# A change to a kernel

A Trainium2 kernel in raw Bass. Each change is traced through the code before it is run; then its result is given, and at the end why.

## The inputs

From the reference program:

~~~python
kernel_name = 'mk_conv_preact_d1_conv_nchw256_r2_446599'
~~~

The reference program's inputs, by name, type and shape:

~~~text
x: float32 [8, 128, 32, 32]
L0_conv_wih_d: float32 [384, 128]
L0_conv_whh_d: float32 [384, 128]
L0_conv_cw_d: float32 [128, 128, 3]
L0_conv_cb_d: float32 [128]
L0_conv_wih_u: float32 [384, 128]
L0_conv_whh_u: float32 [384, 128]
L0_conv_cw_u: float32 [128, 128, 3]
L0_conv_cb_u: float32 [128]
L0_conv_wih_l: float32 [384, 128]
L0_conv_whh_l: float32 [384, 128]
L0_conv_cw_l: float32 [128, 128, 3]
L0_conv_cb_l: float32 [128]
L0_conv_wih_r: float32 [384, 128]
L0_conv_whh_r: float32 [384, 128]
L0_conv_cw_r: float32 [128, 128, 3]
L0_conv_cb_r: float32 [128]
L0_conv_w_comb: float32 [128, 512]
L0_conv_b_comb: float32 [128]
~~~

## The kernel

This version passes the check below. Parts that the changes do not touch are left out, as marked.

~~~python
import concourse.bass as bass
import concourse.mybir as mybir
B, C, H, W = 8, 128, 32, 32
GROUPS = 32
GROUP_C = C // GROUPS
LINE = W
STEPS = H
COLS = B * LINE
PAD = LINE + 2
SPACE = H * W
DIRS = 3
GATES = 3
TAPS = 3
DIR_BLOCKS = 2 * GATES + TAPS
BLOCKS = DIRS + DIRS * DIR_BLOCKS
SETS = 2 * DIRS + 1
EPS = 1e-5
ACT_SCALE = 512.0
W_TOP = 2.0 ** 14
LEAST_SUM = 2.0 ** -100
HI, LO = 0, 1
COMB = DIRS
OUT_COLS = 512
CHUNK_ROWS = OUT_COLS // W
# ... lines 25 to 41 stand in the diff
    ALU, ACT = mybir.AluOpType, mybir.ActivationFunctionType
    with ExitStack() as ctx:
        def sb(name, shape, dt):
            return ctx.enter_context(nc.sbuf_tensor(name, shape, dt))
        def sem(name):
            return ctx.enter_context(nc.semaphore(name))
        def per_dir(name):
            return [sem(f"{name}_{k}") for k in range(DIRS)]
        ctx_store = [sb(f"ctx_store_{k}", [C, 2, STEPS, B, PAD], f16) for k in range(DIRS)]
        x_rows = sb("x_rows", [C, 2, H, B, W], f16)
        x_col = sb("x_col", [C, 2, B, H], f16)
        x32 = sb("x32", [C, B, H, W], f32)
        w_parts = sb("w_parts", [C, 2, BLOCKS, C], f16)
        rz = [sb(f"rz_{k}", [C, 2, COLS], f32) for k in range(DIRS)]
        npre = [sb(f"npre_{k}", [C, COLS], f32) for k in range(DIRS)]
        nval = [sb(f"nval_{k}", [C, COLS], f32) for k in range(DIRS)]
        hval = [sb(f"hval_{k}", [C, COLS], f32) for k in range(DIRS)]
        context = [sb(f"context_{k}", [C, B, PAD], f32) for k in range(DIRS)]
# ... lines 60 to 89 stand in the diff
            return ctx.enter_context(nc.psum_tensor(name, [C, 512], f32))
        rz_bank = [bank(f"rz_bank_{k}") for k in range(DIRS)]
        n_bank = [bank(f"n_bank_{k}") for k in range(DIRS)]
# ... lines 93 to 99 stand in the diff
        pool_built = sem("pool_built")
# ... lines 101 to 106 stand in the diff
        var_avg = sem("var_avg")
        var_eps = sem("var_eps")
        pow_done = sem("pow_done")
        x_factor = sem("x_factor")
# ... lines 111 to 125 stand in the diff
        n_ready = per_dir("n_ready")
        conv_ready = per_dir("conv_ready")
        sig_done = per_dir("sig_done")
        rh_done = per_dir("rh_done")
# ... lines 130 to 138 left out
        y_ready = sem("y_ready")
        y_rows_summed = sem("y_rows_summed")
        x_biased = sem("x_biased")
        y_summed = sem("y_summed")
        y_stored = sem("y_stored")
        def line(k, step):
            return step if k == 0 else step * -1 + (STEPS - 1)
        def lagged(t, j, lag):
            return (j - lag) % DIRS, t + (j - lag) // DIRS
        def exists(step, last=STEPS - 1):
            return not isinstance(step, int) or 0 <= step <= last
# ... lines 150 to 159 stand in the diff
                for j in range(DIRS):
                    block(t, j)
        def ahead(eng, *operands):
            for x in operands:
                if isinstance(x, int):
                    continue
                if isinstance(x, bass.AP):
                    eng.lower_ap(x)
                else:
                    eng.compute_val(x)
        def context_lines(k, s, part):
            return ctx_store[k][:, part, line(k, s), :, :].rearrange("p b l -> p (b l)")
# ... lines 172 to 199 stand in the diff
                sp.dma_start(out_d[b, :, part * CHUNK_ROWS:(part + 1) * CHUNK_ROWS, :]
                             .rearrange("c h w -> c (h w)"), y_sb[:, c, :]) \
                    .then_inc(y_stored, 16)
            sp.wait_ge(y_stored, 16 * B * CHUNKS_B)
        @block.gpsimd
        def _(pool):
            nc.gpsimd.memset(minus_half[:], -0.5)
            nc.gpsimd.memset(group_avg[:], 1.0 / GROUP_C).then_inc(pool_built, 1)
            groups = group_avg[:].rearrange("p (g c) -> p g c", g=GROUPS)
            pool.wait_ge(pool_built, 1)
            nc.gpsimd.affine_select(out=groups, in_=groups, compare_op=ALU.is_ge, fill=0.0, base=0,
                                    pattern=[[-GROUP_C, GROUPS], [0, GROUP_C]],
                                    channel_multiplier=1).then_inc(pool_built, 1)
            pool.wait_ge(pool_built, 2)
# ... lines 214 to 309 stand in the diff
                                     ACT.Copy).then_inc(x_col_done, 1)
            def gates(k, s):
                act.wait_ge(rz_ready[k], s + 1)
                nc.scalar.activation(rz[k][:].rearrange("p g c -> p (g c)"), rz_bank[k][:],
                                     ACT.Sigmoid, scale=gate_scale(k)).then_inc(sig_done[k], 1)
            def new_value(k, s):
                if is_first(s):
                    act.wait_ge(n_ready[k], 1)
                    nc.scalar.activation(nval[k][:], n_bank[k][:, 0:COLS], ACT.Tanh,
                                         scale=gate_scale(k)).then_inc(n_done[k], 1)
# ... lines 320 to 322 left out
            def hidden(k, s):
                act.wait_ge(conv_ready[k], s + 1)
                nc.scalar.activation(hval[k][:], conv_bank[k % 2][:, 0:COLS], ACT.Tanh,
                                     bias=biases[:, k:k + 1], scale=conv_scale(k)).then_inc(h_done[k], 1)
            def context_hi(k, s):
                act.wait_ge(ctx_done[k], s + 1)
                nc.scalar.activation(context_lines(k, s, HI), context[k][:].rearrange("p b l -> p (b l)"),
                                     ACT.Copy, scale=ACT_SCALE).then_inc(ctx_hi_done[k], 1)
            def hidden_hi(k, s):
                act.wait_ge(h_done[k], s + 1)
                nc.scalar.activation(h_parts[k][:, HI, :], hval[k][:], ACT.Copy, scale=ACT_SCALE) \
                    .then_inc(h_hi_done[k], 1)
            def steps(t, j):
                now, nxt, before = lagged(t, j, 0), lagged(t, j, -1), lagged(t, j, 1)
                starting = is_first(t)
                if exists(now[1]):
                    ahead(act, now[1], now[1] + 1, line(*now) * (B * PAD))
                    new_value(*now)
                if exists(before[1], STEPS - 2) and not starting:
# ... lines 342 to 364 stand in the diff
        def _(dve):
            chained = [0]
            def chain(instruction):
# ... lines 368 to 373 stand in the diff
                    rows = slice(i * CHUNK_ROWS, (i + 1) * CHUNK_ROWS)
# ... lines 375 to 460 stand in the diff
                zh, z = rz[k][:, 0, :], rz[k][:, 1, :]
                dve.wait_ge(n_done[k], s + 1)
                if is_first(s):
                    dve.wait_ge(sig_done[k], 1)
                nc.vector.scalar_tensor_tensor(nval[k][:], z, 1.0, nval[k][:], ALU.subtract,
                                               ALU.mult).then_inc(zn_done[k], 1)
                dve.wait_ge(zn_done[k], s + 1)
                if is_first(s):
                    nc.vector.tensor_scalar(context[k][:, :, 1:1 + LINE], lines(nval[k][:]), -1.0, None,
                                            ALU.mult).then_inc(ctx_done[k], 1)
                else:
                    nc.vector.tensor_tensor(out=context[k][:, :, 1:1 + LINE], in0=lines(zh),
                                            in1=lines(nval[k][:]), op=ALU.subtract).then_inc(ctx_done[k], 1)
            def reset_hidden(k, s):
                dve.wait_ge(sig_done[k], s + 1)
                dve.wait_ge(n_ready[k], s + 1)
                nc.vector.scalar_tensor_tensor(npre[k][:], n_bank[k][:, COLS:2 * COLS], gate_scale(k),
                                               rz[k][:, 0, :], ALU.mult, ALU.mult).then_inc(rh_done[k], 1)
            def context_lo(k, s):
                dve.wait_ge(ctx_hi_done[k], s + 1)
                nc.vector.scalar_tensor_tensor(
                    context_lines(k, s, LO), context[k][:].rearrange("p b l -> p (b l)"), ACT_SCALE,
                    context_lines(k, s, HI), ALU.mult, ALU.subtract).then_inc(ctx_lo_done[k], 1)
            def tanh_argument(k, s):
                dve.wait_ge(rh_done[k], s)
                nc.vector.scalar_tensor_tensor(npre[k][:], n_bank[k][:, 0:COLS], gate_scale(k),
                                               npre[k][:], ALU.mult, ALU.add).then_inc(npre_done[k], 1)
            def hidden_lo(k, s):
                dve.wait_ge(h_hi_done[k], s + 1)
                nc.vector.scalar_tensor_tensor(h_parts[k][:, LO, :], hval[k][:], ACT_SCALE,
                                               h_parts[k][:, HI, :], ALU.mult,
                                               ALU.subtract).then_inc(h_lo_done[k], 1)
            def z_times_h(k):
                nc.vector.tensor_tensor(out=rz[k][:, 0, :], in0=rz[k][:, 1, :], in1=hval[k][:], op=ALU.mult)
            def steps(t, j):
                now, nxt, before = lagged(t, j, 0), lagged(t, j, -1), lagged(t, j, 1)
                if exists(now[1]):
                    ahead(dve, now[1] + 1, context_lines(*now, HI), context_lines(*now, LO))
                    blend(*now)
# ... lines 500 to 507 stand in the diff
                if exists(before[1], STEPS - 2):
                    hidden_lo(*before)
                if exists(nxt[1]) and not is_first(nxt[1]):
                    z_times_h(nxt[0])
            dve.wait_ge(sides_zero, DIRS)
            blocks(dve, steps)
            for c in range(B * CHUNKS_B):
# ... lines 515 to 537 stand in the diff
                if hi_or_lo == HI:
                    last = nc.tensor.matmul(out, w_block(LO, k, n), parts(HI), start=False, stop=False,
                                            skip_group_check=True)
                return last
            def input_products(k, s):
                first = is_first(s)
                def x_parts(part):
                    store = x_col if k == 2 else x_rows[:, :, line(k, s), :, :]
                    return store[:, part, :, :].rearrange("p b l -> p (b l)")
                ahead(pe, s, x_parts(HI), x_parts(LO))
                if k == 2:
                    pe.wait_ge(x_col_done, s + 1)
                if not first:
                    pe.wait_ge(sig_done[k], s)
                for gate in range(2):
                    out = rz_bank[k][:, gate * COLS:(gate + 1) * COLS]
                    passes(out, k, gate, x_parts, HI, start=gate == 0)
                    last = passes(out, k, gate, x_parts, LO, stop=first and gate == 1)
                if first:
                    last.then_inc(rz_ready[k], 1)
                elif isinstance(s, int) and s == 1:
# ... lines 559 to 579 left out
            def convolution(k, s):
# ... lines 581 to 589 left out
                for part in (HI, LO):
                    if part == LO:
                        pe.wait_ge(ctx_lo_done[k], s + 1)
                    for tap in range(TAPS):
                        last = passes(out, k, 2 * GATES + tap,
                                      lambda p: tap_lines(p, tap), part,
                                      start=part == HI and tap == 0, stop=tap == TAPS - 1)
                last.then_inc(conv_ready[k], 1)
            def chunk_part(c, k):
                b, part = divmod(c, CHUNKS_B)
                rows = slice(part * CHUNK_ROWS, (part + 1) * CHUNK_ROWS)
                out = y_bank[c % RING][:].rearrange("p (h w) -> p h w", h=CHUNK_ROWS)
                def ctx_part(p):
                    return ctx_store[k][:, p, rows, b, 1:1 + LINE]
                nc.tensor.matmul(out, w_parts[:, HI, k, :], ctx_part(HI), start=k == 0, stop=False,
                                 skip_group_check=True)
                nc.tensor.matmul(out, w_parts[:, LO, k, :], ctx_part(HI), start=False, stop=False,
                                 skip_group_check=True)
                return nc.tensor.matmul(out, w_parts[:, HI, k, :], ctx_part(LO), start=False,
                                        stop=k == 1, skip_group_check=True)
            def chunk_columns(c):
                b, part = divmod(c, CHUNKS_B)
                out = y_col_bank[c % RING][:].rearrange("p (w h) -> p w h", w=W)
                def ctx_part(p):
                    return ctx_store[2][:, p, :, b, 1 + part * CHUNK_ROWS:1 + (part + 1) * CHUNK_ROWS]
                nc.tensor.matmul(out, w_parts[:, HI, 2, :], ctx_part(HI), start=True, stop=False,
                                 skip_group_check=True)
                nc.tensor.matmul(out, w_parts[:, LO, 2, :], ctx_part(HI), start=False, stop=False,
                                 skip_group_check=True)
                return nc.tensor.matmul(out, w_parts[:, HI, 2, :], ctx_part(LO), start=False, stop=True,
# ... lines 620 to 649 stand in the diff
            for c in (2, 3):
                chunk_part(c, 0)
            pe.wait_ge(ctx_lo_done[1], STEPS)
            for c in range(RING):
                chunk_part(c, 1)
            pe.wait_ge(ctx_lo_done[2], STEPS)
            for c in range(RING):
                chunk_columns(c).then_inc(y_ready, 1)
            for c in range(RING, B * CHUNKS_B):
                pe.wait_ge(y_summed, c - RING + 1)
                for k in range(DIRS - 1):
                    chunk_part(c, k)
                chunk_columns(c).then_inc(y_ready, 1)
def _weight_sets():
    sets = []
# ... lines 665 to 672 stand in the diff
    import concourse.bacc as bacc
    from concourse.bass_utils import run_bass_kernel_spmd
    blocks = [np.asarray(inputs["L0_conv_w_comb"]).T.reshape(DIRS + 1, C, C)[:DIRS]
              .transpose(1, 0, 2).reshape(C, DIRS * C)]
    for d in ("d", "u", "r"):
        blocks.append(np.asarray(inputs[f"L0_conv_wih_{d}"]).T)
        blocks.append(np.asarray(inputs[f"L0_conv_whh_{d}"]).T)
        blocks.append(np.asarray(inputs[f"L0_conv_cw_{d}"]).transpose(1, 2, 0).reshape(C, TAPS * C))
# ... lines 681 to 688 left out
    aps = [nc.dram_tensor(f"{n}_dram", a.shape, mybir.dt.from_np(a.dtype), kind="ExternalInput").ap()
           for n, a in arrays.items()]
    out = nc.dram_tensor("out_dram", (B, C, H, W), mybir.dt.float32, kind="ExternalOutput").ap()
    build(nc, *aps, out)
    return run_bass_kernel_spmd(nc, [{f"{n}_dram": a for n, a in arrays.items()}], core_ids=[0]).results[0]["out_dram"]
~~~

## The check

Each version is built for the chip and then run in the instruction-level simulator with its race detector on. The run must end, and the outputs must be finite and agree with the reference within bounds. A version can fail by a data race, a semaphore race, a deadlock, NaN or inf, wrong values, a read of memory that it has not written, or a refusal by the build. The simulator fills memory that was never written with NaN and refuses most reads of bytes that still belong to an earlier tile. The race detector takes semaphore waits and drains, with what follows from them, as order. Queue order serves between TensorE's matmuls and transposes, except in the row-tile case below; on another engine it does not order a compute instruction's write after an earlier compute instruction's read, whatever the distance. It also counts as data races, when nothing orders them, two engines on one PSUM bank and 32-partition quadrant, reads included; two matmuls from different row tiles of one tiling mode into one bank and quadrant; and two Pool instructions in which different Q7 cores both read or both write the same 16 partitions, the cores being counted from each operand's start partition. A wait on an engine's compute instruction covers its earlier compute instructions. Most reads of SBUF or PSUM bytes last written under another tensor's name are refused, padding included.

## Change 1, to the kernel above

~~~diff
--- before.py
+++ after.py
@@ -25,17 +25,46 @@
 CHUNKS_B = SPACE // OUT_COLS
 RING = 4
 COMB_SET = SETS - 1
-BATCHES = ((0, 3), (3, 7), (7, 8))
-ACT_IMAGES = (0, 1, 3)
-DVE_IMAGES = (2, 4, 5, 6, 7)
-POOL_IMAGES = 2
-EDGE = 4
-LAST_COLS = 2
-WHOLE_IMAGES = 3
-REST_HI_IN_BLOCK = {(0, 0): (4,), (0, 1): (5, 6), (0, 2): (7,)}
-REST_LO_AHEAD = 3
-REST_LO_IN_BLOCK = {(0, 0): (3,), (0, 1): (4, 5), (0, 2): (6,), (1, 0): (7,)}
-WARM_PRODUCTS = 8
+ACT_IMAGES = (2, 5)
+ACT_NORMED = (5, 6, 7)
+SET_GROUPS = ((0, 2), (2, SETS))
+UNROLLED = 11
+FRONT_WARM, CHAIN_WARM, LAST_WARM = 12, 4, 6
+class Cells:
+    def __init__(self, rows, cols=(0, W)):
+        self.rows, self.cols = slice(*rows), slice(*cols)
+        self.shape = rows[1] - rows[0], cols[1] - cols[0]
+FIRST_ROWS, LAST_ROWS = Cells((0, 2)), Cells((H - 2, H))
+LAST_COLS = Cells((2, H - 2), (W - 4, W))
+SPLIT_IN_BLOCK = {
+    (0, 0): LAST_COLS,
+    (1, 0): Cells((2, 4), (0, W - 4)),
+    (1, 1): Cells((H - 4, H - 2), (0, W - 4)),
+    (1, 2): Cells((4, 6), (0, W - 4)),
+    (2, 0): Cells((8, H - 8), (W - 8, W - 4)),
+    (2, 1): Cells((H - 6, H - 4), (0, W - 4)),
+    (2, 2): Cells((6, 8), (0, W - 4)),
+    (3, 0): Cells((H - 8, H - 6), (0, W - 4)),
+    (4, 0): Cells((8, 10), (0, W - 8)),
+    (4, 2): Cells((H - 10, H - 8), (0, W - 8)),
+    (5, 1): Cells((12, H - 12), (W - 12, W - 8)),
+    (6, 0): Cells((10, 12), (0, W - 8)),
+    (6, 2): Cells((H - 12, H - 10), (0, W - 8)),
+    (7, 2): Cells((12, 14), (0, W - 12)),
+    (8, 1): Cells((14, 16), (0, W - 12)),
+    (9, 0): Cells((16, 18), (0, W - 12)),
+    (9, 2): Cells((18, 20), (0, W - 12)),
+}
+SPLIT_BLOCKS = sorted(SPLIT_IN_BLOCK)
+WAIT_SPLITS = ((0, 0), (1, 2), (2, 0), (3, 2), (4, 0), (7, 2), (8, 0), (10, 1))
+SPLITS = 2 + len(SPLIT_BLOCKS)
+def splits_before(t, j):
+    return 2 + sum(block < (t, j) for block in SPLIT_BLOCKS)
+UNITS = ("in 0", "rec 0", "conv 0", "in 1", "in 2", "conv 1", "rec 1", "conv 2", "rec 2", "comb")
+UNIT_IN_BLOCK = {(0, 0): "in 2", (0, 1): "conv 1", (0, 2): "rec 1", (1, 0): "conv 2", (1, 1): "rec 2",
+                 (3, 1): "comb"}
+CORE_ON_ACT = {(0, 1): (5,), (0, 2): (6,), (1, 0): (7,)}
+CORE_ON_DVE = {(0, 1): (0, 1), (0, 2): (2, 3), (1, 0): (4,)}
 def build(nc, x_d, w_d, bias_d, out_d):
     from contextlib import ExitStack
     f32, f16, i32 = mybir.dt.float32, mybir.dt.float16, mybir.dt.int32
@@ -60,30 +89,32 @@
         h_parts = [sb(f"h_parts_{k}", [C, 2, COLS], f16) for k in range(DIRS)]
         biases = sb("biases", [C, DIRS + 1], f32)
         abs_sum = sb("abs_sum", [C, SETS], f32)
-        allsum = sb("allsum", [C, SETS], f32)
         pow2 = sb("pow2", [C, SETS], f32)
         w_scale = sb("w_scale", [C, SETS], f32)
         descale = sb("descale", [C, SETS], f32)
         first_sigmoid = sb("first_sigmoid", [C, 1], f32)
         group_avg = sb("group_avg", [C, C], f32)
+        unit_diag = sb("unit_diag", [C, C], f32)
+        ones = sb("ones", [SETS, C], f32)
+        peak = [sb(f"peak_{n}", [SETS, 1], f32) for n in range(2)]
+        peak_diag = [sb(f"peak_diag_{n}", [SETS, SETS], f32) for n in range(2)]
+        image_sum = sb("image_sum", [C, len(ACT_IMAGES)], f32)
+        minus_mean = sb("minus_mean", [C, len(ACT_IMAGES)], f32)
+        square_sum = sb("square_sum", [C, len(ACT_IMAGES)], f32)
         stats = sb("stats", [C, B, CHUNKS_B, 6], f32)
         meanvar = sb("meanvar", [C, B, 2], f32)
         gmean = sb("gmean", [C, B], f32)
         dev = sb("dev", [C, B], f32)
         gvar = sb("gvar", [C, B], f32)
         minus_half = sb("minus_half", [C, B], f32)
-        inv_std = sb("inv_std", [C, B], f32)
         x_scale = sb("x_scale", [C, B], f32)
         x_shift = sb("x_shift", [C, B], f32)
-        def two_images(k, part):
-            lines = slice(STEPS // 2, STEPS) if k == 0 else slice(0, STEPS // 2)
-            return ctx_store[k][:, part, lines, :, :].rearrange("p t b l -> p (t b l)")[:, 0:4 * SPACE] \
-                .bitcast(f32).rearrange("p (i h w) -> p i h w", i=2, h=H)
-        x_norm = [two_images(k, part)[:, i, :, :] for k in (0, 2) for part in range(2) for i in range(2)]
         w32 = ctx_store[1][:].rearrange("p a t b l -> p (a t b l)")[:, 0:2 * BLOCKS * C] \
             .bitcast(f32).rearrange("p (n c) -> p n c", n=BLOCKS)
-        magnitudes = ctx_store[2][:].rearrange("p a t b l -> p (a t b l)")[:, 0:2 * BLOCKS * C] \
-            .bitcast(f32).rearrange("p (n c) -> p n c", n=BLOCKS)
+        unused = ctx_store[2][:].rearrange("p a t b l -> p (a t b l)")
+        magnitudes = unused[:, 0:2 * BLOCKS * C].bitcast(f32).rearrange("p (n c) -> p n c", n=BLOCKS)
+        summed = unused[:, 2 * BLOCKS * C:2 * BLOCKS * C + 4 * SPACE * len(ACT_IMAGES)].bitcast(f32) \
+            .rearrange("p (i h w) -> p i h w", i=2 * len(ACT_IMAGES), h=H)
         y_sb = x_rows[:].rearrange("p a h b w -> p (a h b w)").bitcast(f32) \
             .rearrange("p (n s) -> p n s", n=B * CHUNKS_B)
         def bank(name):
@@ -93,7 +124,8 @@
         conv_bank = [bank(f"conv_bank_{i}") for i in range(2)]
         y_bank = [rz_bank[0], n_bank[0], rz_bank[1], n_bank[1]]
         y_col_bank = [conv_bank[0], conv_bank[1], rz_bank[2], n_bank[2]]
-        avg_bank = [conv_bank[0], conv_bank[1], n_bank[2]]
+        peak_bank = [conv_bank[0], n_bank[2]]
+        avg_bank = conv_bank[1]
         w_loaded = [sem(f"w_loaded_{k}") for k in range(DIRS + 1)]
         bias_loaded = sem("bias_loaded")
         x_loaded = [sem(f"x_loaded_{b}") for b in range(B)]
@@ -101,6 +133,8 @@
         sides_zero = sem("sides_zero")
         stats_done = sem("stats_done")
         aggr_done = sem("aggr_done")
+        act_stats = sem("act_stats")
+        act_moments = sem("act_moments")
         mean_avg = sem("mean_avg")
         dve_chain = sem("dve_chain")
         spread_done = sem("spread_done")
@@ -111,15 +145,13 @@
         x_normed = sem("x_normed")
         x_normed_act = sem("x_normed_act")
         x_hi_done = sem("x_hi_done")
-        x_lo_pool = sem("x_lo_pool")
-        x_lo_dve = sem("x_lo_dve")
-        rest_hi_done = sem("rest_hi_done")
-        rest_lo_done = sem("rest_lo_done")
+        x_lo_done = sem("x_lo_done")
         x_col_done = sem("x_col_done")
         sum_done = sem("sum_done")
-        allsum_done = sem("allsum_done")
+        sums_turned = sem("sums_turned")
+        peak_done = sem("peak_done")
+        peak_spread = sem("peak_spread")
         scale_done = sem("scale_done")
-        w_scaled = sem("w_scaled")
         w_hi_done = sem("w_hi_done")
         w_lo_done = sem("w_lo_done")
         rz_ready = per_dir("rz_ready")
@@ -150,10 +182,10 @@
         def is_first(step):
             return isinstance(step, int) and step == 0
         def blocks(eng, block):
-            for t in (0, 1):
+            for t in range(UNROLLED):
                 for j in range(DIRS):
                     block(t, j)
-            with eng.Fori(2, STEPS - 1) as t:
+            with eng.Fori(UNROLLED, STEPS - 1) as t:
                 for j in range(DIRS):
                     block(t, j)
             for t in (STEPS - 1, STEPS):
@@ -172,28 +204,45 @@
         def w_block(part, k, n):
             return w_parts[:, part, DIRS + k * DIR_BLOCKS + n, :]
         def gate_scale(k):
-            return descale[:, k:k + 1]
+            return descale[:, 2 * k:2 * k + 1]
         def residual(c):
             b, part = divmod(c, CHUNKS_B)
             return x32[:, b, part * CHUNK_ROWS:(part + 1) * CHUNK_ROWS, :].rearrange("p h w -> p (h w)")
         def conv_scale(k):
-            return descale[:, DIRS + k:DIRS + k + 1]
-        def edge_rows(ap):
-            return ap.rearrange("p (g r) w -> p g r w", r=EDGE)[:, 0:H // EDGE:H // EDGE - 1, :, :]
-        def last_columns(ap):
-            return ap[:, EDGE:H - EDGE, W - LAST_COLS:W]
-        def rest(ap):
-            return ap[:, EDGE:H - EDGE, 0:W - LAST_COLS]
+            return descale[:, 2 * k + 1:2 * k + 2]
+        def edges(ap):
+            return ap.rearrange("p (g r) w -> p g (r w)", r=2)[:, 0:H // 2:H // 2 - 1, :]
+        def strip(ap):
+            return ap[:, LAST_COLS.rows, LAST_COLS.cols]
+        def core(ap):
+            return ap[:, LAST_COLS.rows, 0:LAST_COLS.cols.start]
+        def all_images(ap, cells):
+            return ap[:, cells.rows, :, cells.cols].rearrange("p h b w -> p b h w")
+        def unit_blocks(unit):
+            kind, *k = UNITS[unit].split()
+            if kind == "comb":
+                return COMB_SET, 0, DIRS
+            k = int(k[0])
+            first = DIRS + k * DIR_BLOCKS + GATES * ("in", "rec", "conv").index(kind)
+            return 2 * k + (kind == "conv"), first, first + GATES
+        def merged(ap):
+            return ap.rearrange("p n c -> p (n c)")
         block = ctx.enter_context(nc.Block())
         @block.sync
         def _(sp):
-            for k in list(range(DIRS)) + [COMB]:
+            def load_weights(k):
                 lo, hi = (DIRS + k * DIR_BLOCKS, DIRS + (k + 1) * DIR_BLOCKS) if k != COMB else (0, DIRS)
                 sp.dma_start(w32[:, lo:hi, :], w_d[:, lo * C:hi * C].rearrange("p (n c) -> p n c", c=C)) \
                     .then_inc(w_loaded[k], 16)
+            load_weights(0)
             for b in range(B):
                 sp.dma_start(x32[:, b, :, :], x_d[b, :, :, :]).then_inc(x_loaded[b], 16)
+            for k in (1, 2, COMB):
+                load_weights(k)
             sp.dma_start(biases[:], bias_d).then_inc(bias_loaded, 16)
+            sp.wait_ge(x_lo_done, SPLITS)
+            for b in range(B):
+                sp.dma_start(x32[:, b, :, :], x_d[b, :, :, :]).then_inc(x_loaded[b], 16)
             for c in range(B * CHUNKS_B):
                 b, part = divmod(c, CHUNKS_B)
                 sp.wait_ge(y_summed, c + 1)
@@ -214,96 +263,76 @@
             nc.gpsimd.affine_select(out=groups, in_=groups, compare_op=ALU.is_ge, fill=0.0,
                                     base=GROUP_C - 1, pattern=[[GROUP_C, GROUPS], [0, GROUP_C]],
                                     channel_multiplier=-1).then_inc(pool_built, 1)
+            nc.gpsimd.memset(ones[:], 1.0)
+            nc.gpsimd.memset(unit_diag[:], 1.0).then_inc(pool_built, 1)
+            pool.wait_ge(pool_built, 4)
+            nc.gpsimd.affine_select(out=unit_diag[:], in_=unit_diag[:], compare_op=ALU.is_ge, fill=0.0, base=0,
+                                    pattern=[[-1, C]], channel_multiplier=1).then_inc(pool_built, 1)
+            pool.wait_ge(pool_built, 5)
+            nc.gpsimd.affine_select(out=unit_diag[:], in_=unit_diag[:], compare_op=ALU.is_ge, fill=0.0, base=0,
+                                    pattern=[[1, C]], channel_multiplier=-1).then_inc(pool_built, 1)
             for k in range(DIRS):
                 nc.gpsimd.memset(context[k][:, :, 0:PAD:PAD - 1], 0.0).then_inc(sides_zero, 1)
-            pool.wait_ge(sum_done, SETS)
-            nc.gpsimd.partition_all_reduce(allsum[:], abs_sum[:], C, bass.bass_isa.ReduceOp.max) \
-                .then_inc(allsum_done, 1)
-            def inverse_deviation(n):
-                first, end = BATCHES[n]
-                pool.wait_ge(var_eps, n + 1)
-                nc.gpsimd.tensor_tensor(out=inv_std[:, first:end], in0=gvar[:, first:end],
-                                        in1=minus_half[:, first:end], op=ALU.pow).then_inc(pow_done, 1)
-            def weights_lo(s):
-                _, lo, hi = WEIGHT_SETS[s]
-                pool.wait_ge(w_hi_done, s + 1)
-                nc.gpsimd.tensor_tensor(out=w_parts[:, LO, lo:hi, :], in0=w32[:, lo:hi, :],
-                                        in1=w_parts[:, HI, lo:hi, :], op=ALU.subtract) \
-                    .then_inc(w_lo_done, 1)
-            def x_lo(b):
-                pool.wait_ge(x_hi_done, b + 1)
-                for cells in (edge_rows, last_columns):
-                    nc.gpsimd.tensor_tensor(out=cells(x_rows[:, LO, :, b, :]), in0=cells(x_norm[b]),
-                                            in1=cells(x_rows[:, HI, :, b, :]),
-                                            op=ALU.subtract).then_inc(x_lo_pool, 1)
-            weights_lo(0)
-            weights_lo(1)
-            inverse_deviation(0)
-            for s in range(2, COMB_SET):
-                weights_lo(s)
-            for b in range(POOL_IMAGES):
-                x_lo(b)
-            inverse_deviation(1)
-            inverse_deviation(2)
-            pool.wait_ge(rest_lo_done, B)
-            weights_lo(COMB_SET)
+            pool.wait_ge(var_eps, 1)
+            nc.gpsimd.tensor_tensor(out=x_scale[:], in0=gvar[:], in1=minus_half[:], op=ALU.pow) \
+                .then_inc(pow_done, 1)
         @block.scalar
         def _(act):
             act.wait_ge(pool_built, 1)
             nc.scalar.activation(first_sigmoid[:], minus_half[:, 0:1], ACT.Sigmoid)
-            for k in range(DIRS + 1):
+            moments = [0]
+            def moment(instruction):
+                moments[0] += 1
+                instruction.then_inc(act_moments, 1)
+                act.wait_ge(act_moments, moments[0])
+            def magnitude_sums(k):
                 act.wait_ge(w_loaded[k], 16)
                 for n, lo, hi in WEIGHT_SETS[2 * k:2 * k + 2]:
                     nc.scalar.activation(magnitudes[:, lo:hi, :], w32[:, lo:hi, :], ACT.Abs,
                                          accum_out=abs_sum[:, n:n + 1]).then_inc(sum_done, 1)
-            act.wait_ge(scale_done, 1)
-            def scale_weights(s):
-                n, lo, hi = WEIGHT_SETS[s]
-                nc.scalar.activation(w32[:, lo:hi, :], w32[:, lo:hi, :], ACT.Copy,
-                                     scale=w_scale[:, n:n + 1]).then_inc(w_scaled, 1)
-            def weights_hi(s):
-                _, lo, hi = WEIGHT_SETS[s]
-                act.wait_ge(w_scaled, s + 1)
-                nc.scalar.activation(w_parts[:, HI, lo:hi, :], w32[:, lo:hi, :], ACT.Copy) \
-                    .then_inc(w_hi_done, 1)
-            def normalise(b):
-                act.wait_ge(x_factor, 1 if b < BATCHES[0][1] else 2)
-                nc.scalar.activation(x_norm[b], x32[:, b, :, :], ACT.Identity,
+            def image_moments(b):
+                i = ACT_IMAGES.index(b)
+                act.wait_ge(x_loaded[b], 16)
+                moment(nc.scalar.activation(summed[:, 2 * i, :, :], x32[:, b, :, :], ACT.Identity,
+                                            accum_out=image_sum[:, i:i + 1]))
+                moment(nc.scalar.activation(minus_mean[:, i:i + 1], image_sum[:, i:i + 1], ACT.Copy,
+                                            scale=-1.0 / SPACE))
+                nc.scalar.activation(meanvar[:, b, 0:1], minus_mean[:, i:i + 1], ACT.Copy, scale=-1.0) \
+                    .then_inc(act_stats, 1)
+                moment(nc.scalar.activation(summed[:, 2 * i + 1, :, :], x32[:, b, :, :], ACT.Square,
+                                            bias=minus_mean[:, i:i + 1], accum_out=square_sum[:, i:i + 1]))
+                nc.scalar.activation(meanvar[:, b, 1:2], square_sum[:, i:i + 1], ACT.Copy, scale=1.0 / SPACE) \
+                    .then_inc(act_stats, 1)
+            def weights_hi(unit):
+                n, lo, hi = unit_blocks(unit)
+                act.wait_ge(scale_done, 1 if n < SET_GROUPS[0][1] else 2)
+                nc.scalar.activation(w_parts[:, HI, lo:hi, :], w32[:, lo:hi, :], ACT.Copy,
+                                     scale=w_scale[:, n:n + 1]).then_inc(w_hi_done, 1)
+            def normalise(b, cells):
+                act.wait_ge(x_factor, 1)
+                nc.scalar.activation(cells(x32[:, b, :, :]), cells(x32[:, b, :, :]), ACT.Identity,
                                      bias=x_shift[:, b:b + 1], scale=x_scale[:, b:b + 1]) \
                     .then_inc(x_normed_act, 1)
-            def rest_hi(b):
-                nc.scalar.activation(rest(x_rows[:, HI, :, b, :]), rest(x_norm[b]), ACT.Copy) \
-                    .then_inc(rest_hi_done, 1)
-            def image_hi(b):
-                if b in ACT_IMAGES:
-                    act.wait_ge(x_normed_act, ACT_IMAGES.index(b) + 1)
-                else:
-                    act.wait_ge(x_normed, DVE_IMAGES.index(b) + 1)
-                if b < WHOLE_IMAGES:
-                    nc.scalar.activation(x_rows[:, HI, :, b, :], x_norm[b], ACT.Copy).then_inc(x_hi_done, 1)
-                else:
-                    nc.scalar.activation(edge_rows(x_rows[:, HI, :, b, :]), edge_rows(x_norm[b]), ACT.Copy)
-                    nc.scalar.activation(last_columns(x_rows[:, HI, :, b, :]), last_columns(x_norm[b]),
-                                         ACT.Copy).then_inc(x_hi_done, 1)
-            scale_weights(0)
-            for s in range(COMB_SET):
-                if s + 1 < COMB_SET:
-                    scale_weights(s + 1)
-                else:
-                    normalise(0)
-                weights_hi(s)
-            normalise(1)
-            for b in range(WHOLE_IMAGES):
-                image_hi(b)
-            scale_weights(COMB_SET)
-            weights_hi(COMB_SET)
-            normalise(3)
-            for b in range(WHOLE_IMAGES, B):
-                image_hi(b)
-            rest_hi(WHOLE_IMAGES)
+            def x_hi(cells, normed):
+                act.wait_ge(x_normed, normed * (B - len(ACT_NORMED)))
+                act.wait_ge(x_normed_act, normed * len(ACT_NORMED))
+                nc.scalar.activation(all_images(x_rows[:, HI, :, :, :], cells),
+                                     x32[:, :, cells.rows, cells.cols], ACT.Copy).then_inc(x_hi_done, 1)
+            magnitude_sums(0)
+            image_moments(ACT_IMAGES[0])
+            for unit in range(3):
+                weights_hi(unit)
+            image_moments(ACT_IMAGES[1])
+            for k in (1, 2, COMB):
+                magnitude_sums(k)
+            for b in ACT_NORMED:
+                normalise(b, edges)
+            x_hi(FIRST_ROWS, 1)
+            x_hi(LAST_ROWS, 1)
+            for b in ACT_NORMED:
+                normalise(b, strip)
+            weights_hi(UNITS.index("in 1"))
             act.wait_ge(bias_loaded, 16)
-            act.wait_ge(x_lo_pool, 2 * POOL_IMAGES)
-            act.wait_ge(x_lo_dve, 2 * (B - POOL_IMAGES))
             act.wait_ge(sides_zero, DIRS)
             def column(s):
                 nc.scalar.activation(x_col[:], x_rows[:, :, :, :, line(2, s)].rearrange("p a h b -> p a b h"),
@@ -342,23 +371,30 @@
                     hidden(*before)
                 if exists(nxt[1]):
                     gates(*nxt)
-                for b in REST_HI_IN_BLOCK.get((t, j), ()) if isinstance(t, int) else ():
-                    rest_hi(b)
+                if isinstance(t, int):
+                    if (t, j) in UNIT_IN_BLOCK:
+                        weights_hi(UNITS.index(UNIT_IN_BLOCK[t, j]))
+                    for b in CORE_ON_ACT.get((t, j), ()):
+                        normalise(b, core)
+                    if (t, j) in SPLIT_IN_BLOCK:
+                        x_hi(SPLIT_IN_BLOCK[t, j], 2 if t == 0 else 3)
                 if exists(now[1]):
                     context_hi(*now)
                 if exists(before[1], STEPS - 2):
                     if starting:
                         hidden(*before)
                     hidden_hi(*before)
+                if isinstance(t, int) and (t, j) == (0, 0):
+                    act.wait_ge(x_lo_done, splits_before(0, 1))
+                    column(0)
                 if j == DIRS - 1 and exists(t + 1):
-                    if isinstance(t, int) and t == 1:
-                        act.wait_ge(w_lo_done, SETS)
-                        act.wait_ge(rest_lo_done, B)
+                    if isinstance(t, int) and (t + 1) % 4 == 0 and t < UNROLLED:
+                        act.wait_ge(x_lo_done, splits_before(t, j))
                     column(t + 1)
-            column(0)
             gates(0, 0)
             blocks(act, steps)
             for c in range(B * CHUNKS_B):
+                act.wait_ge(x_loaded[c // CHUNKS_B], 32)
                 nc.scalar.activation(residual(c), residual(c), ACT.Identity,
                                      bias=biases[:, DIRS:DIRS + 1]).then_inc(x_biased, 1)
         @block.vector
@@ -368,6 +404,7 @@
                 chained[0] += 1
                 instruction.then_inc(dve_chain, 1)
                 dve.wait_ge(dve_chain, chained[0])
+            counted = [0]
             def image_stats(b):
                 dve.wait_ge(x_loaded[b], 16)
                 for i in range(CHUNKS_B):
@@ -375,86 +412,88 @@
                     nc.vector.bn_stats(out=stats[:, b, i, :],
                                        in_=x32[:, b, rows, :].rearrange("p h w -> p (h w)")) \
                         .then_inc(stats_done, 1)
-                dve.wait_ge(stats_done, CHUNKS_B * (b + 1))
+                counted[0] += CHUNKS_B
+                dve.wait_ge(stats_done, counted[0])
                 nc.vector.bn_aggr(out=meanvar[:, b, :], in_=stats[:, b, :, :].rearrange("p i s -> p (i s)")) \
                     .then_inc(aggr_done, 1)
-            def spread(n):
-                ims = slice(*BATCHES[n])
-                dve.wait_ge(mean_avg, n + 1)
-                chain(nc.vector.tensor_copy(gmean[:, ims], avg_bank[n][:, ims]))
-                chain(nc.vector.tensor_tensor(out=dev[:, ims], in0=meanvar[:, ims, 0], in1=gmean[:, ims],
+            def spread():
+                dve.wait_ge(mean_avg, 1)
+                chain(nc.vector.tensor_tensor(out=dev[:], in0=meanvar[:, :, 0], in1=avg_bank[:, 0:B],
                                               op=ALU.subtract))
-                chain(nc.vector.tensor_tensor(out=dev[:, ims], in0=dev[:, ims], in1=dev[:, ims], op=ALU.mult))
-                nc.vector.tensor_tensor(out=dev[:, ims], in0=dev[:, ims], in1=meanvar[:, ims, 1],
+                chain(nc.vector.tensor_tensor(out=dev[:], in0=dev[:], in1=dev[:], op=ALU.mult))
+                nc.vector.tensor_tensor(out=dev[:], in0=dev[:], in1=meanvar[:, :, 1],
                                         op=ALU.add).then_inc(spread_done, 1)
-            def variance(n):
-                first, end = BATCHES[n]
-                dve.wait_ge(var_avg, n + 1)
-                nc.vector.tensor_scalar(gvar[:, first:end], avg_bank[n][:, B + first:B + end], EPS, None,
-                                        ALU.add).then_inc(var_eps, 1)
-            def factor(n):
-                ims = slice(*BATCHES[n])
-                dve.wait_ge(pow_done, n + 1)
-                chain(nc.vector.tensor_scalar(x_scale[:, ims], inv_std[:, ims], ACT_SCALE, None, ALU.mult))
-            def shift(n):
-                ims = slice(*BATCHES[n])
-                nc.vector.scalar_tensor_tensor(x_shift[:, ims], gmean[:, ims], -1.0, x_scale[:, ims],
+                nc.vector.tensor_copy(gmean[:], avg_bank[:, 0:B])
+            def variance():
+                dve.wait_ge(var_avg, 1)
+                nc.vector.tensor_scalar(gvar[:], avg_bank[:, B:2 * B], EPS, ACT_SCALE ** -2, ALU.add,
+                                        ALU.mult).then_inc(var_eps, 1)
+            def shift():
+                dve.wait_ge(pow_done, 1)
+                nc.vector.scalar_tensor_tensor(x_shift[:], gmean[:], -1.0, x_scale[:],
                                                ALU.mult, ALU.mult).then_inc(x_factor, 1)
-            def normalise(b):
-                nc.vector.tensor_scalar(x_norm[b].rearrange("p h w -> p (h w)"),
-                                        x32[:, b, :, :].rearrange("p h w -> p (h w)"),
+            def normalise(b, cells):
+                nc.vector.tensor_scalar(cells(x32[:, b, :, :]), cells(x32[:, b, :, :]),
                                         gmean[:, b:b + 1], x_scale[:, b:b + 1],
                                         ALU.subtract, ALU.mult).then_inc(x_normed, 1)
-            def x_lo(b):
-                dve.wait_ge(x_hi_done, b + 1)
-                for cells in (edge_rows, last_columns):
-                    nc.vector.tensor_tensor(out=cells(x_rows[:, LO, :, b, :]), in0=cells(x_norm[b]),
-                                            in1=cells(x_rows[:, HI, :, b, :]),
-                                            op=ALU.subtract).then_inc(x_lo_dve, 1)
-            def rest_lo(b):
-                if b >= WHOLE_IMAGES:
-                    dve.wait_ge(rest_hi_done, b - WHOLE_IMAGES + 1)
-                nc.vector.tensor_tensor(out=rest(x_rows[:, LO, :, b, :]), in0=rest(x_norm[b]),
-                                        in1=rest(x_rows[:, HI, :, b, :]),
-                                        op=ALU.subtract).then_inc(rest_lo_done, 1)
-            def weight_scales():
-                dve.wait_ge(allsum_done, 1)
-                chain(nc.vector.tensor_scalar(allsum[:], allsum[:], LEAST_SUM, None, ALU.max))
-                chain(nc.vector.tensor_scalar(pow2[:].bitcast(i32), allsum[:].bitcast(i32), 0x7F800000, None,
+            lo_count = [0]
+            def x_lo(cells):
+                lo_count[0] += 1
+                dve.wait_ge(x_hi_done, lo_count[0])
+                nc.vector.tensor_tensor(out=all_images(x_rows[:, LO, :, :, :], cells),
+                                        in0=x32[:, :, cells.rows, cells.cols],
+                                        in1=all_images(x_rows[:, HI, :, :, :], cells),
+                                        op=ALU.subtract).then_inc(x_lo_done, 1)
+            def weights_lo(unit):
+                n, lo, hi = unit_blocks(unit)
+                dve.wait_ge(w_hi_done, unit + 1)
+                nc.vector.scalar_tensor_tensor(merged(w_parts[:, LO, lo:hi, :]), merged(w32[:, lo:hi, :]),
+                                               w_scale[:, n:n + 1], merged(w_parts[:, HI, lo:hi, :]),
+                                               ALU.mult, ALU.subtract).then_inc(w_lo_done, 1)
+            def sets_peak(n):
+                sets = SET_GROUPS[n][1] - SET_GROUPS[n][0]
+                dve.wait_ge(sums_turned, n + 1)
+                chain(nc.vector.tensor_reduce(peak[n][0:sets, :], peak_bank[n][0:sets, 0:C],
+                                              mybir.AxisListType.X, ALU.max))
+                nc.vector.tensor_scalar(peak_diag[n][0:sets, 0:sets], unit_diag[0:sets, 0:sets],
+                                        peak[n][0:sets, :], LEAST_SUM, ALU.mult, ALU.max) \
+                    .then_inc(peak_done, 1)
+            def weight_scales(n):
+                sets = slice(*SET_GROUPS[n])
+                count = sets.stop - sets.start
+                dve.wait_ge(peak_spread, n + 1)
+                chain(nc.vector.tensor_scalar(pow2[:, sets].bitcast(i32),
+                                              peak_bank[n][:, C:C + count].bitcast(i32), 0x7F800000, None,
                                               ALU.bitwise_and))
-                chain(nc.vector.tensor_scalar(descale[:], pow2[:], 1.0 / (W_TOP * ACT_SCALE), None, ALU.mult))
-                chain(nc.vector.reciprocal(w_scale[:], pow2[:]))
-                nc.vector.tensor_scalar(w_scale[:], w_scale[:], W_TOP, None, ALU.mult).then_inc(scale_done, 1)
+                chain(nc.vector.tensor_scalar(descale[:, sets], pow2[:, sets], 1.0 / (W_TOP * ACT_SCALE), None,
+                                              ALU.mult))
+                chain(nc.vector.reciprocal(w_scale[:, sets], pow2[:, sets]))
+                nc.vector.tensor_scalar(w_scale[:, sets], w_scale[:, sets], W_TOP, None, ALU.mult) \
+                    .then_inc(scale_done, 1)
+            dve_normed = [b for b in range(B) if b not in ACT_NORMED]
             image_stats(0)
-            weight_scales()
+            sets_peak(0)
             image_stats(1)
-            image_stats(2)
-            spread(0)
+            weight_scales(0)
             image_stats(3)
-            variance(0)
             image_stats(4)
-            factor(0)
-            shift(0)
-            image_stats(5)
+            weights_lo(0)
+            weights_lo(1)
             image_stats(6)
-            normalise(2)
-            spread(1)
             image_stats(7)
-            variance(1)
-            x_lo(2)
-            spread(2)
-            factor(1)
-            shift(1)
-            normalise(4)
-            variance(2)
-            normalise(5)
-            normalise(6)
-            factor(2)
-            normalise(7)
-            for b in range(3, B):
-                x_lo(b)
-            for b in range(REST_LO_AHEAD):
-                rest_lo(b)
+            spread()
+            weights_lo(2)
+            variance()
+            shift()
+            for b in dve_normed:
+                normalise(b, edges)
+            sets_peak(1)
+            x_lo(FIRST_ROWS)
+            weight_scales(1)
+            x_lo(LAST_ROWS)
+            for b in dve_normed:
+                normalise(b, strip)
+            weights_lo(UNITS.index("in 1"))
             def lines(ap):
                 return ap.rearrange("p (b l) -> p b l", b=B)
             def blend(k, s):
@@ -500,8 +539,13 @@
                 if exists(nxt[1]) and not is_first(nxt[1]):
                     reset_hidden(*nxt)
                 if exists(now[1]):
-                    for b in REST_LO_IN_BLOCK.get((t, j), ()) if isinstance(t, int) else ():
-                        rest_lo(b)
+                    if isinstance(t, int):
+                        if (t, j) in UNIT_IN_BLOCK:
+                            weights_lo(UNITS.index(UNIT_IN_BLOCK[t, j]))
+                        for b in CORE_ON_DVE.get((t, j), ()):
+                            normalise(b, core)
+                        if (t, j) in SPLIT_IN_BLOCK:
+                            x_lo(SPLIT_IN_BLOCK[t, j])
                     context_lo(*now)
                 if exists(nxt[1]) and not is_first(nxt[1]):
                     tanh_argument(*nxt)
@@ -515,23 +559,48 @@
                 dve.wait_ge(y_ready, c + 1)
                 dve.wait_ge(x_biased, c + 1)
                 nc.vector.scalar_tensor_tensor(y_sb[:, c, :], y_bank[c % RING][:],
-                                               descale[:, 2 * DIRS:2 * DIRS + 1], residual(c),
+                                               descale[:, COMB_SET:COMB_SET + 1], residual(c),
                                                ALU.mult, ALU.add).then_inc(y_rows_summed, 1)
                 dve.wait_ge(y_rows_summed, c + 1)
                 y_rows = y_sb[:, c, :].rearrange("p (h w) -> p h w", h=CHUNK_ROWS)
                 nc.vector.scalar_tensor_tensor(
                     y_rows, y_col_bank[c % RING][:].rearrange("p (w h) -> p h w", w=W),
-                    descale[:, 2 * DIRS:2 * DIRS + 1], y_rows, ALU.mult, ALU.add).then_inc(y_summed, 1)
+                    descale[:, COMB_SET:COMB_SET + 1], y_rows, ALU.mult, ALU.add).then_inc(y_summed, 1)
         @block.tensor
         def _(pe):
-            pe.wait_ge(pool_built, 3)
-            for n, (first, end) in enumerate(BATCHES):
-                pe.wait_ge(aggr_done, end)
-                nc.tensor.matmul(avg_bank[n][:, first:end], group_avg[:], meanvar[:, first:end, 0],
-                                 start=True, stop=True).then_inc(mean_avg, 1)
-                pe.wait_ge(spread_done, n + 1)
-                nc.tensor.matmul(avg_bank[n][:, B + first:B + end], group_avg[:], dev[:, first:end],
-                                 start=True, stop=True).then_inc(var_avg, 1)
+            def turn_sums(n):
+                first, end = SET_GROUPS[n]
+                pe.wait_ge(sum_done, end)
+                nc.tensor.matmul(peak_bank[n][0:end - first, 0:C], abs_sum[:, first:end], unit_diag[:],
+                                 start=True, stop=True).then_inc(sums_turned, 1)
+            def spread_peaks(n):
+                first, end = SET_GROUPS[n]
+                pe.wait_ge(peak_done, n + 1)
+                nc.tensor.matmul(peak_bank[n][:, C:C + end - first], ones[0:end - first, :],
+                                 peak_diag[n][0:end - first, 0:end - first], start=True, stop=True) \
+                    .then_inc(peak_spread, 1)
+            def warm(products):
+                for _ in range(products):
+                    nc.tensor.matmul(rz_bank[2][:], w_block(HI, 0, 0),
+                                     merged(w_parts[:, HI, DIRS:DIRS + OUT_COLS // C, :]),
+                                     start=True, stop=True, skip_group_check=True)
+            pe.wait_ge(pool_built, 6)
+            turn_sums(0)
+            spread_peaks(0)
+            pe.wait_ge(w_hi_done, 2)
+            warm(FRONT_WARM)
+            pe.wait_ge(aggr_done, B - len(ACT_IMAGES))
+            pe.wait_ge(act_stats, 2 * len(ACT_IMAGES))
+            nc.tensor.matmul(avg_bank[:, 0:B], group_avg[:], meanvar[:, :, 0],
+                             start=True, stop=True).then_inc(mean_avg, 1)
+            warm(CHAIN_WARM)
+            pe.wait_ge(spread_done, 1)
+            nc.tensor.matmul(avg_bank[:, B:2 * B], group_avg[:], dev[:],
+                             start=True, stop=True).then_inc(var_avg, 1)
+            warm(CHAIN_WARM)
+            turn_sums(1)
+            spread_peaks(1)
+            warm(LAST_WARM)
             def passes(out, k, n, parts, hi_or_lo, start=False, stop=False):
                 last = nc.tensor.matmul(out, w_block(HI, k, n), parts(hi_or_lo), start=start,
                                         stop=stop and hi_or_lo == LO, skip_group_check=True)
@@ -620,30 +689,30 @@
                                         skip_group_check=True)
             def steps(t, j):
                 k, s = lagged(t, j, 2)
+                if isinstance(s, int) and s == 0:
+                    pe.wait_ge(w_lo_done, UNITS.index(f"conv {k}") + 1)
                 if exists(s, STEPS - 2):
                     convolution(k, s)
                 if j == 2 and isinstance(t, int) and t == STEPS - 1:
-                    pe.wait_ge(w_lo_done, SETS)
+                    pe.wait_ge(w_lo_done, len(UNITS))
                     pe.wait_ge(npre_done[0], STEPS - 1)
                     pe.wait_ge(ctx_lo_done[0], STEPS)
                     for c in (0, 1):
                         chunk_part(c, 0)
                 k, s = lagged(t, j, 0)
+                if isinstance(s, int) and s == 1:
+                    pe.wait_ge(w_lo_done, UNITS.index(f"rec {k}") + 1)
                 if exists(s) and not is_first(s):
                     hidden_products(k, s)
-                if isinstance(t, int) and (t, j) == (1, 2):
-                    pe.wait_ge(rest_lo_done, B)
                 k, s = lagged(t, j, -1)
+                if isinstance(t, int) and t < UNROLLED and (t, j) in WAIT_SPLITS:
+                    pe.wait_ge(x_lo_done, splits_before(t, j))
+                if isinstance(s, int) and s == 0:
+                    pe.wait_ge(w_lo_done, UNITS.index(f"in {k}") + 1)
                 if exists(s):
                     input_products(k, s)
-            pe.wait_ge(w_lo_done, COMB_SET)
-            for _ in range(WARM_PRODUCTS):
-                nc.tensor.matmul(rz_bank[2][:], w_block(HI, 0, 0),
-                                 w_parts[:, HI, DIRS:DIRS + OUT_COLS // C, :].rearrange("p n c -> p (n c)"),
-                                 start=True, stop=True, skip_group_check=True)
-            pe.wait_ge(x_lo_pool, 2 * POOL_IMAGES)
-            pe.wait_ge(x_lo_dve, 2 * (B - POOL_IMAGES))
-            pe.wait_ge(var_eps, len(BATCHES))
+            pe.wait_ge(x_lo_done, 1)
+            pe.wait_ge(w_lo_done, 1)
             input_products(0, 0)
             blocks(pe, steps)
             pe.wait_ge(npre_done[1], STEPS - 1)
@@ -665,8 +734,8 @@
     for k in range(DIRS):
         first = DIRS + k * DIR_BLOCKS
         conv = first + 2 * GATES
-        sets += [(k, first, conv), (DIRS + k, conv, first + DIR_BLOCKS)]
-    return sets + [(2 * DIRS, 0, DIRS)]
+        sets += [(2 * k, first, conv), (2 * k + 1, conv, first + DIR_BLOCKS)]
+    return sets + [(COMB_SET, 0, DIRS)]
 WEIGHT_SETS = _weight_sets()
 def kernel(**inputs):
     import numpy as np
~~~

### Trace

1. The diff, in order.
 - Constants: `BATCHES` and the edge/rest tables give way to `Cells`, `SPLIT_IN_BLOCK` (17 entries, so `SPLITS` = 19), `UNITS` (10), `UNROLLED = 11`.
 - Buffers: `x_norm`, `allsum`, `inv_std` go; `unit_diag`, `ones`, `peak`, `peak_diag`, `image_sum`, `minus_mean`, `square_sum`, and the view `summed` in `ctx_store[2]` come.
 - Banks: `peak_bank` = `conv_bank[0]`, `n_bank[2]`; a single `avg_bank` = `conv_bank[1]`.
 - Semaphores: `act_stats`, `act_moments`, `x_lo_done`, `sums_turned`, `peak_done`, `peak_spread` are added.
 - Sync: weight loads are reordered, and x32 is loaded a second time after `x_lo_done`.
 - Pool: it builds `ones` and `unit_diag` and does one pow; its all-reduce and low-part work go.
 - ACT: moments of two images, fused weight scaling, in-place normalise, split high parts.
 - DVE: one `spread`/`variance`/`shift`, `sets_peak`, `weight_scales(n)`, low parts.
 - PE: turn and spread matmuls, warm products, new waits per unit and split.

2. Does the new scratch fit in `ctx_store[2]`? BLOCKS = 3 + 27 = 30. `magnitudes` takes 2*30*128 = 7680 fp16 elements. `summed` takes 4*1024*2 = 8192, ending at 15872 of 2*32*8*34 = 17408. It fits, with i = 4 images of 1024 fp32.

3. Is w32, in `ctx_store[1]`, overwritten by context lines too soon? It covers elements 0..7679, and one line is 272 elements. Line 28 begins at 7616, so step s = 3 of direction 1 writes over block 29, part of "conv 2". That unit is split at block (1, 0) and the write comes at (3, 1), after `ctx_done[1]` reaches 4, a DVE increment later than that unit's `weights_lo`. "comb" lies in lines 0..2, reached at s = 29 and after. Closed.

4. Pool counts: `pool_built` goes 1, 2, 3, then the `unit_diag` memset gives 4, the two selects 5 and 6. PE waits for 6. `ones` is written before the memset that gives 4, so it is covered as well.

5. Peak path, n = 0: `sum_done` reaches 2 after `magnitude_sums(0)`. The matmul writes `peak_bank[0][0:2, 0:128]` from `abs_sum[:, 0:2]` and the identity. DVE reduces it, chained, and writes `peak_diag` with `peak_done`. PE waits for that, then writes columns 128:130 of the same bank. The DVE read of the bank lies before `peak_done`, so the bank has one user at a time. `weight_scales(0)` waits `peak_spread` 1. For n = 1 five sets go through `n_bank[2]` with `sum_done` 7 and counts of 2. Off-diagonal entries of 2^-100 are harmless to the exponent. Closed.

6. Does the start hang? ACT: `magnitude_sums(0)`, `image_moments(2)`, then `weights_hi(0..2)` on `scale_done` 1. DVE: `image_stats(0)`, `sets_peak(0)`, `image_stats(1)`, `weight_scales(0)` supplies it. DVE `weights_lo(0)`, `weights_lo(1)` need `w_hi_done` 1, 2. PE waits `aggr_done` 6 (images 0, 1, 3, 4, 6, 7) and `act_stats` 4 (two per image). ACT's remaining sums give 7. DVE's `sets_peak(1)` comes after its five edge normalises, and PE's `turn_sums(1)` after `var_avg`, both reachable. No cycle here.

7. The mean and variance bank. `avg_bank` is one tile, `conv_bank[1]`, one 2 KiB bank. PE writes columns 0:8 and increments `mean_avg`. DVE runs `spread`:
 `dve.wait_ge(mean_avg, 1)`;
 the subtract, which reads `avg_bank[:, 0:B]`, chained;
 the square, chained;
 the add `... op=ALU.add).then_inc(spread_done, 1)`;
 then `nc.vector.tensor_copy(gmean[:], avg_bank[:, 0:B])`, with no increment.
 PE runs `pe.wait_ge(spread_done, 1)` and then writes `avg_bank[:, B:2 * B]`.
 Can the copy's read overlap that write? `spread_done` becomes 1 on completion of the add. That covers the add and DVE work before it. The copy is queued behind the add, so the increment says nothing about it.

8. Is there some other order between the copy and the matmul? The intervening PE work is `warm(CHAIN_WARM)`, four matmuls into `rz_bank[2]`, with no wait on DVE. After `spread_done` PE has no further wait before the write. In the other direction, the copy waits for nothing from that matmul; `variance` waits `var_avg`, but it follows the copy. So neither access is ordered before the other. Columns 0:8 and 8:16 are disjoint, but the bank and all four quadrants are the same. The Trainium skill's PSUM page states that a TensorE write and a VectorE read on one bank and quadrant at once raise a collision even at disjoint columns, and that ordering must be by bank and quadrant. The old `spread` put the `gmean` copy first, with `chain`, ahead of `spread_done`; the move is what exposes it.

9. Would the copy also be stale where `shift` reads `gmean`? `shift` waits `pow_done`, which follows `var_eps` from `variance`, a DVE increment later than the copy. That read is covered; only the bank overlap stays open.

10. The second load of x32: SP waits `x_lo_done` 19, after every DVE low part and, through `x_hi_done`, every ACT high part; the normalises precede those. All first-load waits for 16 are past. ACT's tail waits for 32 before the in-place bias. Closed.

11. Normalise counts: `x_normed` reaches 5, 10, 15 for edges, strips and cores; `x_normed_act` 3, 6, 9. The cores of images 0..4 end in DVE block (1, 0), before the low part there; ACT asks for 15 at (1, 0) and DVE does not need that ACT split first. Closed. Some unit products and `hidden_products` lines are left out and are not judged.

12. Weighing: the bank overlap in steps 7 and 8 is unordered on every schedule. The values would probably be right in a simulation without collision effects, so wrong values rank lower. No hang or build refusal was found ahead of it. The forecast is a data race on `conv_bank[1]` between the `gmean` copy and the variance matmul.

Verdict before the run: it fails with a data race (chance of passing: 4 in 100).

### Result

The version failed with a data race.

~~~text
PsumBankConflict: PSUM bank conflict (core 0): PE WRITE(conv_bank_1) and the earlier DVE READ(conv_bank_1) both use PSUM bank 7, partitions 0-31, and nothing orders them: the earlier instruction is DVE instruction #30 and engine PE is only synchronized with DVE instructions through #29.
Prior Instruction I-773 : DVE TensorCopy out=[dt.float32@gmean_set:[[8, 128], [1, 8]]] in=[dt.float32@conv_bank_1_set:[[512, 128], [1, 8]]] 
Current Instruction I-1536 :  PE Matmult wait:S[spread_done]>=1 out=[dt.float32@conv_bank_1_set+8:[[512, 128], [1, 8]]] in=[dt.float32@dev_set:[[8, 128], [1, 8]], dt.float32@group_avg_set:[[128, 128], [1, 128]]] start_tensor_calc=True stop_tensor_calc=True tile_size=(128, 128) tile_position=(0, 0)  update:S[var_avg]++1
~~~

## Trying a fix

Steps 7 and 8 found this fault. The message's DVE instruction #30, I-773, is the `gmean` copy reading `conv_bank_1`; #29 is the add behind `spread_done`; I-1536 is the variance matmul writing from column 8. The copy must precede that increment.

~~~diff
--- before.py
+++ after.py
@@ -422,7 +422,7 @@
                                               op=ALU.subtract))
                 chain(nc.vector.tensor_tensor(out=dev[:], in0=dev[:], in1=dev[:], op=ALU.mult))
+                nc.vector.tensor_copy(gmean[:], avg_bank[:, 0:B])
                 nc.vector.tensor_tensor(out=dev[:], in0=dev[:], in1=meanvar[:, :, 1],
                                         op=ALU.add).then_inc(spread_done, 1)
-                nc.vector.tensor_copy(gmean[:], avg_bank[:, 0:B])
             def variance():
                 dve.wait_ge(var_avg, 1)
~~~

The wait for `spread_done` now covers the copy, so both DVE reads of `conv_bank_1` precede the second write. No count changes. The add still follows the chained square, and `shift` reads `gmean` after `pow_done`, which covers the copy. The other peak and variance reads are already covered. The remaining risk is a second fault in the split tables, the x32 reload or left-out lines, hidden by the early stop. Chance of passing: 87 in 100.

The patched version deadlocked.

~~~text
DeadlockException: Deadlock detected!
simulate(): machine quiescent with 9 timeline(s) still parked — deadlock:
  Core 0: DVE waits for ACT, ACT waits for PE, PE waits for DVE.
  The program has branches, so an instruction said to be still to come may never run.
  Core 0: DVE is stuck at I-857 (EventSemaphore, just before kernel.py:516): sig_done_1 (Sem148) is 1 and must be >= 2. ACT I-236 (Activation, kernel.py:342) would add 1, but comes 1 instruction after I-234, where ACT is stuck; 11 more instructions would add to it.
  Core 0: ACT is stuck at I-234 (Activation, kernel.py:354): conv_ready_2 (Sem146) is 0 and must be >= 1. PE I-1654 (Matmult, kernel.py:605) would add 1, but comes 9 instructions after I-1644, where PE is stuck; 11 more instructions would add to it.
[cut]
~~~

### A second try, on top of the first

The bank conflict is gone; the deadlock it hid now shows. ACT I-234 is `hidden(2, 0)` in its block (1, 0), short of `conv_ready_2`. DVE I-857 is `reset_hidden(1, 1)`, needing ACT's next `gates(1, 1)`. PE's own line is cut, but I-1644 lies 9 instructions before the last of `convolution(2, 0)`'s nine matmuls, which fits its wait for `w_lo_done` 8. `UNIT_IN_BLOCK` gives "conv 2" to block (1, 0), where both halves follow those stuck waits. "rec 2" repeats the slip: at (1, 1) its halves follow `gates(2, 1)` and `reset_hidden(2, 1)`, which need the PE products waiting for count 9. Each unit must move one block earlier. "rec 1" must stay in (0, 2), so that block takes two units, in `UNITS` order.

~~~diff
--- before.py
+++ after.py
@@ -62,6 +62,6 @@
     return 2 + sum(block < (t, j) for block in SPLIT_BLOCKS)
 UNITS = ("in 0", "rec 0", "conv 0", "in 1", "in 2", "conv 1", "rec 1", "conv 2", "rec 2", "comb")
-UNIT_IN_BLOCK = {(0, 0): "in 2", (0, 1): "conv 1", (0, 2): "rec 1", (1, 0): "conv 2", (1, 1): "rec 2",
-                 (3, 1): "comb"}
+UNIT_IN_BLOCK = {(0, 0): ("in 2",), (0, 1): ("conv 1",), (0, 2): ("rec 1", "conv 2"), (1, 0): ("rec 2",),
+                 (3, 1): ("comb",)}
 CORE_ON_ACT = {(0, 1): (5,), (0, 2): (6,), (1, 0): (7,)}
 CORE_ON_DVE = {(0, 1): (0, 1), (0, 2): (2, 3), (1, 0): (4,)}
@@ -374,5 +374,6 @@
                 if isinstance(t, int):
                     if (t, j) in UNIT_IN_BLOCK:
-                        weights_hi(UNITS.index(UNIT_IN_BLOCK[t, j]))
+                        for unit in UNIT_IN_BLOCK[t, j]:
+                            weights_hi(UNITS.index(unit))
                     for b in CORE_ON_ACT.get((t, j), ()):
                         normalise(b, core)
@@ -542,5 +543,6 @@
                     if isinstance(t, int):
                         if (t, j) in UNIT_IN_BLOCK:
-                            weights_lo(UNITS.index(UNIT_IN_BLOCK[t, j]))
+                            for unit in UNIT_IN_BLOCK[t, j]:
+                                weights_lo(UNITS.index(unit))
                         for b in CORE_ON_DVE.get((t, j), ()):
                             normalise(b, core)
~~~

`w_lo_done` 8 now comes from DVE block (0, 2) and 9 from (1, 0), each before the ACT and DVE waits that PE's products release. The unit order and total of ten stay, so the high and low counts still match. The earlier reads of `w32` stay ahead of the context lines. The split waits follow PE's hidden products in each block and close. Left-out waits and a later race remain the risk. Chance of passing: 86 in 100.

The patched version passed the check.

The last run confirms both repairs together; the unit move for "rec 2" was not tested alone, and the patched version was not run on a chip. The patch cures both faults, giving up the copy's place after `spread_done`. "rec 1" need not "stay in (0, 2)": beside "conv 1" in (0, 1) keeps `UNITS` order. That `hidden_products` releases `gates(2, 1)` was a guess at left-out lines.

## Why change 1 failed

The deciding rule, from the Trainium skill's page on PSUM, is that two engines on one bank and 32-partition quadrant must be ordered, reads included. Before the change the `gmean` copy was chained ahead of `spread_done`, and that protected the same bank reuse.

The second fault has its own rule: work that PE waits for must not stand, in an in-order queue, behind a wait that PE's later instructions release. PE runs ahead of ACT and DVE in block numbers: `hidden` for direction 2, step 0 comes in ACT block (1, 0), while PE's convolution for it comes in block (1, 1). A "conv" unit thus has to be split before ACT waits for its result. Inside blocks (0, 2) and (1, 0) the units stand behind `gates` and `reset_hidden`, so here that means an earlier block. Before the change all weight sets but the combining one were split ahead of the blocks, so no such wait stood in front of them.

A chip is exposed to the bank overlap too: the skill page measures TensorE write against a VectorE read at disjoint columns as `PSUM_COLLISION`, with wrong data for the reader. Whether these two short accesses would meet in a given execute was not run.

The trace in hindsight. The forecast was right about the first failure, and by the reported cause; steps 7 and 8 decided it.

It was incomplete about hangs. Step 6 followed the counts only through the start, and step 12 found no hang. The first repaired run then deadlocked in the unrolled blocks: the trace never set the unit splits of `UNIT_IN_BLOCK` against the ACT and DVE waits in front of them. Step 11 looked at such an order for the cores and the split at (1, 0), but not for the weight units.

The first run stopped at the conflict and left steps 3 and 11 open; the patched version ran to the end and passed, with no race or wrong value reported there.

To carry over. When a change moves a PSUM read or write behind the instruction that increments the semaphore releasing another engine, check whether that engine then touches the same bank and quadrant, even at other columns. When it moves preparation work into a pipelined loop, check that each piece stands ahead of the waits that its consumer's results release.
